# A change to a kernel

A Trainium2 kernel in raw Bass. Each change is traced through the code before it is run; then its result is given, and at the end why.

## The inputs

From the reference program:

~~~python
kernel_name = 'mk_dlrm_tower_d1_rec_r8_07d3df'
~~~

The reference program's inputs, by name, type and shape:

~~~text
dense_ctx: float32 [512, 16]
ids: int32 [512, 27]
tbl_0: float32 [1250, 128]
tbl_1: float32 [125000, 128]
tbl_2: float32 [1000, 128]
tbl_3: float32 [1000, 128]
tbl_4: float32 [12500, 128]
tbl_5: float32 [1250, 128]
tbl_6: float32 [1250, 128]
tbl_7: float32 [1250, 128]
tbl_8: float32 [12500, 128]
tbl_9: float32 [1250, 128]
tbl_10: float32 [1250, 128]
tbl_11: float32 [12500, 128]
tbl_12: float32 [1000, 128]
tbl_13: float32 [1250, 128]
tbl_14: float32 [12500, 128]
tbl_15: float32 [12500, 128]
tbl_16: float32 [1000, 128]
tbl_17: float32 [1000, 128]
tbl_18: float32 [12500, 128]
tbl_19: float32 [1000, 128]
tbl_20: float32 [12500, 128]
tbl_21: float32 [12500, 128]
tbl_22: float32 [1250, 128]
tbl_23: float32 [1250, 128]
tbl_24: float32 [1000, 128]
tbl_25: float32 [1000, 128]
tbl_26: float32 [1250, 128]
W_top1: float32 [367, 512]
b_top1: float32 [512]
W_top2: float32 [512, 256]
b_top2: float32 [256]
W_top3: float32 [256, 1]
~~~

## The kernel

This version passes the check below.

~~~python
import concourse.bass as bass
import concourse.mybir as mybir
from contextlib import ExitStack
F32 = mybir.dt.float32
F32R = mybir.dt.float32r
I32 = mybir.dt.int32
ALU = mybir.AluOpType
ACT = mybir.ActivationFunctionType
P = 128
BATCH, D, DENSE = 512, 128, 16
H1, H2 = 512, 256
ROWS = [1250, 125000, 1000, 1000, 12500, 1250, 1250, 1250, 12500, 1250, 1250, 12500, 1000, 1250,
        12500, 12500, 1000, 1000, 12500, 1000, 12500, 12500, 1250, 1250, 1000, 1000, 1250]
NF = len(ROWS)
BLOCKS = BATCH // P
TP = 125
SMALL = [f for f in range(NF) if ROWS[f] == 1000] + [f for f in range(NF) if ROWS[f] == 1250][:1]
BIG = [f for f in range(NF) if f not in SMALL]
ORDER = SMALL + BIG
NS = len(SMALL)
CHUNKS = [ROWS[f] // TP for f in SMALL]
MAXCH = max(CHUNKS)
PIECES = [[(0, CHUNKS[t] // 2), (CHUNKS[t] // 2, CHUNKS[t])] if t == 0 else [(0, CHUNKS[t])]
          for t in range(NS)]
PIECE0 = [sum(len(p) for p in PIECES[:t]) for t in range(NS)]
RUN = 4
KINDS = sorted(set(CHUNKS))
DONE = [sum(CHUNKS[:t + 1]) for t in range(NS)]
BYACT = 2
LOWAT = 1
RAWS, SPLITS, HOTS, EBANKS = 3, 2, 10, 3
GROUP = 4
GROUPS = [list(range(q, min(q + GROUP, NF))) for q in range(NS, NF, GROUP)]
EARLY = 2
ALL_GROUPS = range(len(GROUPS))
ND = NF - 1
FOLDS = ND // 2
NPAIR = FOLDS * NF
ZW = NPAIR + DENSE
KCH = [(k, min(P, ZW - k)) for k in range(0, ZW, P)]
LANES = 32
QUADS = P // LANES
GCOLS = LANES // 2 * ND
def pair_rows():
    rows = []
    for k in range(FOLDS):
        for p in range(NF):
            a, b = (p, k + 1) if p <= k else (NF - 1 - p, NF - 1 - k)
            i, j = sorted((ORDER[a], ORDER[b]))
            rows.append(j * (j - 1) // 2 + i)
    return rows + list(range(NPAIR, ZW))
def build(nc, ids, small_ids, tables, dense, w1, b1, w2, b2, w3, out):
    ctx = ExitStack()
    with ctx:
        def sb(name, shape, dt=F32):
            return ctx.enter_context(nc.sbuf_tensor(name, shape, dt))
        def ps(name, shape):
            return ctx.enter_context(nc.psum_tensor(name, shape, F32))
        def sem(name):
            return ctx.enter_context(nc.semaphore(name))
        idx = sb("idx", [P, BLOCKS, NF], I32)
        sids = sb("sids", [TP, RAWS, BATCH], I32)
        raw = sb("raw", [TP, RAWS, MAXCH * D])
        hi = sb("hi", [TP, SPLITS, MAXCH * D], F32R)
        lo = sb("lo", [TP, SPLITS, MAXCH * D], F32R)
        hot = sb("hot", [TP, HOTS, BATCH], F32R)
        square = sb("square", [TP, 2, BATCH])
        negrow = sb("negrow", [TP, len(KINDS), MAXCH])
        rowid = sb("rowid", [TP, len(KINDS), MAXCH])
        ident = sb("ident", [P, P])
        upper = sb("upper", [P, FOLDS, NF])
        got = sb("got", [P, BLOCKS, NF - NS, D])
        et_flat = sb("et_flat", [P, BATCH * NF + LANES - NF])
        et = et_flat[:, 0:BATCH * NF].rearrange("p (b q) -> p b q", q=NF)
        dots = sb("dots", [P, ND, LANES])
        z = sb("z", [P, BLOCKS, ZW])
        zt = sb("zt", [P, len(KCH), P])
        h1t = sb("h1t", [P, H1 // P, P])
        h2t = sb("h2t", [P, H2 // P, P])
        y = sb("y", [P, BLOCKS])
        w1s = sb("w1s", [P, len(KCH), H1])
        w2s = sb("w2s", [P, H1 // P, H2])
        w3s = sb("w3s", [P, H2 // P])
        b1s = sb("b1s", [P, H1 // P])
        b2s = sb("b2s", [P, H2 // P])
        emb = [ps(f"emb{i}", [P, BATCH]) for i in range(EBANKS)]
        gram = ps("gram", [P, 2, 512])
        hid = [ps(f"hid{i}", [P, 2, 256]) for i in range(2)]
        tail = ps("tail", [P, 512])
        zbank = [tail] * (BLOCKS - 1) + [emb[0]]
        hid2 = [tail[:, 0:P], hid[0][:, 0, P:2 * P]]
        def z_lines(c):
            return z[:, c, 0:NPAIR].rearrange("p (k i) -> p k i", i=NF)
        idx_in = sem("idx_in")
        table_in = [sem(f"table_in{n}") for n in range(sum(len(p) for p in PIECES))]
        sids_in = [sem(f"sids_in{t}") for t in range(NS)]
        dense_in = sem("dense_in")
        w1_in, w2_in, vec_in = sem("w1_in"), sem("w2_in"), sem("vec_in")
        filled, consts, rows_made = sem("filled"), sem("consts"), sem("rows_made")
        pad_set = sem("pad_set")
        hi_made, lo_made = sem("hi_made"), sem("lo_made")
        hot_made, act_hot_made, hot_used = sem("hot_made"), sem("act_hot_made"), sem("hot_used")
        squared, warmed = sem("squared"), sem("warmed")
        emb_full, emb_copied = sem("emb_full"), sem("emb_copied")
        gathered = [[sem(f"gathered{c}_{g}") for g in range(len(GROUPS))] for c in range(BLOCKS)]
        gram_full, dots_made = sem("gram_full"), sem("dots_made")
        folded, z_made = sem("folded"), sem("z_made")
        zt_full, zt_copied = sem("zt_full"), sem("zt_copied")
        h1_full, h1_made = sem("h1_full"), sem("h1_made")
        h2_full, h2_made, h2_high_made = sem("h2_full"), sem("h2_made"), sem("h2_high_made")
        y_full, y_copied, y_out = sem("y_full"), sem("y_copied"), sem("y_out")
        block = ctx.enter_context(nc.Block())
        @block.sync
        def _(sp):
            sp.dma_start(idx[:, :, :], ids.rearrange("(p c) f -> p c f", c=BLOCKS)).then_inc(idx_in, 16)
            for t in range(NS):
                if t >= RAWS:
                    sp.wait_ge(hot_used, DONE[t - RAWS])
                sp.dma_start(sids[:, t % RAWS, :], small_ids[t, :].partition_broadcast(TP)).then_inc(sids_in[t], 16)
                for n, (a, b) in enumerate(PIECES[t]):
                    sp.dma_start(raw[:, t % RAWS, a * D:b * D],
                                 tables[SMALL[t]].rearrange("(p c) d -> p (c d)", p=TP)[:, a * D:b * D]
                                 ).then_inc(table_in[PIECE0[t] + n], 16)
                if t == RAWS - 1:
                    sp.dma_start(z[:, :, NPAIR:ZW], dense.rearrange("(p c) d -> p c d", c=BLOCKS)).then_inc(dense_in, 16)
                    for n, (k, rows) in enumerate(KCH):
                        sp.dma_start(w1s[0:rows, n, :], w1[k:k + rows, :]).then_inc(w1_in, 16)
                    sp.dma_start(w2s[:, :, :], w2.rearrange("(k p) m -> p k m", p=P)).then_inc(w2_in, 16)
                    sp.dma_start(w3s[:, :], w3).then_inc(vec_in, 16)
                    sp.dma_start(b1s[:, :], b1).then_inc(vec_in, 16)
                    sp.dma_start(b2s[:, :], b2).then_inc(vec_in, 16)
            sp.wait_ge(y_copied, BLOCKS)
            sp.dma_start(out.rearrange("(p c) o -> p (c o)", c=BLOCKS), y[:, :]).then_inc(y_out, 16)
            sp.wait_ge(y_out, 16)
        @block.gpsimd
        def _(pool):
            for n, ch in enumerate(KINDS):
                nc.gpsimd.iota(rowid[:, n, 0:ch], pattern=[[1, ch]], base=0, channel_multiplier=ch,
                               allow_small_or_imprecise_dtypes=True).then_inc(rows_made, 1)
                nc.gpsimd.iota(negrow[:, n, 0:ch], pattern=[[-1, ch]], base=0, channel_multiplier=-ch,
                               allow_small_or_imprecise_dtypes=True).then_inc(rows_made, 1)
            nc.gpsimd.memset(ident[:, :], 0.0).then_inc(filled, 1)
            nc.gpsimd.memset(upper[:, :, :], 0.0).then_inc(filled, 1)
            pool.wait_ge(filled, 2)
            nc.gpsimd.affine_select(out=ident[:, :], in_=ident[:, :], compare_op=ALU.not_equal, fill=1.0,
                                    base=0, pattern=[[-1, P]], channel_multiplier=1).then_inc(consts, 1)
            nc.gpsimd.affine_select(out=upper[:, :, :], in_=upper[:, :, :], compare_op=ALU.is_ge, fill=1.0,
                                    base=0, pattern=[[1, FOLDS], [-1, NF]], channel_multiplier=0).then_inc(consts, 1)
            pool.wait_ge(idx_in, 16)
            for c in range(BLOCKS):
                for g, slots in enumerate(GROUPS):
                    for q in slots:
                        pool.indirect_dma_start(got[:, c, q - NS, :], None, tables[ORDER[q]][:, :],
                                                bass.IndirectOffsetOnAxis(idx[:, c, ORDER[q]:ORDER[q] + 1], 0)
                                                ).then_inc(gathered[c][g], 16)
        @block.scalar
        def _(act):
            def split_high(t):
                if t >= SPLITS:
                    act.wait_ge(hot_used, DONE[t - SPLITS])
                for n, (a, b) in enumerate(PIECES[t]):
                    act.wait_ge(table_in[PIECE0[t] + n], 16)
                    nc.scalar.activation(hi[:, t % SPLITS, a * D:b * D], raw[:, t % RAWS, a * D:b * D],
                                         ACT.Copy).then_inc(hi_made, 1)
            def copy_small(t):
                act.wait_ge(hot_used, DONE[t])
                nc.scalar.activation(et[:, :, t], emb[t % EBANKS][:, :], ACT.Copy).then_inc(emb_copied, 1)
            def copy_groups(c, which):
                for g in which:
                    n = NS + c * len(GROUPS) + g
                    slots = GROUPS[g]
                    act.wait_ge(emb_full, n - NS + 1)
                    nc.scalar.activation(
                        et[:, c * P:(c + 1) * P, slots[0]:slots[-1] + 1].rearrange("p b q -> p q b"),
                        emb[n % EBANKS][:, 0:len(slots) * P].rearrange("p (q b) -> p q b", b=P),
                        ACT.Copy).then_inc(emb_copied, 1)
            def one_hots(t):
                act.wait_ge(sids_in[t], 16)
                for i in range(BYACT):
                    ch, m = CHUNKS[t] - BYACT + i, BYACT * t + i
                    if m == 0:
                        act.wait_ge(warmed, 1)
                    if m >= 2:
                        act.wait_ge(act_hot_made, m - 1)
                    nc.scalar.activation(square[:, m % 2, :], sids[:, t % RAWS, :], ACT.Square,
                                         bias=negrow[:, KINDS.index(CHUNKS[t]), ch:ch + 1]
                                         ).then_inc(squared, 1)
                for i in range(BYACT):
                    n, m = DONE[t] - BYACT + i, BYACT * t + i
                    act.wait_ge(squared, m + 1)
                    if n >= HOTS:
                        act.wait_ge(hot_used, n - HOTS + 1)
                    nc.scalar.activation(hot[:, n % HOTS, :], square[:, m % 2, :], ACT.Relu,
                                         bias=1.0, scale=-1.0).then_inc(act_hot_made, 1)
            def relu_1(c):
                for half in range(2):
                    act.wait_ge(h1_full, 2 * c + half + 1)
                    for i in range(2):
                        m = 2 * half + i
                        last = nc.scalar.activation(h1t[:, m, :], hid[half][:, i, 0:P], ACT.Relu,
                                                    bias=b1s[:, m:m + 1])
                    last.then_inc(h1_made, 1)
            def relu_2(c):
                act.wait_ge(h2_full, c + 1)
                nc.scalar.activation(h2t[:, 0, :], hid2[0], ACT.Relu, bias=b2s[:, 0:1]).then_inc(h2_made, 1)
            act.wait_ge(rows_made, 2 * len(KINDS))
            nc.scalar.activation(square[:, 0, 0:1], negrow[:, 0, 0:1], ACT.Square).then_inc(warmed, 1)
            split_high(0)
            one_hots(0)
            for t in range(NS):
                if t + 1 < NS:
                    split_high(t + 1)
                    one_hots(t + 1)
                copy_small(t)
            copy_groups(0, ALL_GROUPS)
            act.wait_ge(vec_in, 48)
            for c in range(BLOCKS + 1):
                if c > 0:
                    relu_1(c - 1)
                if c < BLOCKS:
                    act.wait_ge(dots_made, 2 * c + 1)
                    nc.scalar.activation(z_lines(c), dots[:, 0:FOLDS, 0:NF], ACT.Copy).then_inc(folded, 1)
                if c > 0:
                    relu_2(c - 1)
                if c + 1 < BLOCKS:
                    copy_groups(c + 1, ALL_GROUPS)
        @block.vector
        def _(dve):
            nc.vector.memset(et_flat[:, BATCH * NF:], 0.0).then_inc(pad_set, 1)
            dve.wait_ge(rows_made, 2 * len(KINDS))
            for t in range(NS):
                dve.wait_ge(sids_in[t], 16)
                for ch in range(CHUNKS[t] - BYACT):
                    for n, (a, b) in enumerate(PIECES[t]):
                        if ch == a + LOWAT:
                            dve.wait_ge(hi_made, PIECE0[t] + n + 1)
                            nc.vector.tensor_tensor(
                                lo[:, t % SPLITS, a * D:b * D], raw[:, t % RAWS, a * D:b * D],
                                hi[:, t % SPLITS, a * D:b * D].bitcast(F32), ALU.subtract).then_inc(lo_made, 1)
                    n = DONE[t] - CHUNKS[t] + ch
                    if n >= HOTS:
                        dve.wait_ge(hot_used, n - HOTS + 1)
                    nc.vector.tensor_scalar(hot[:, n % HOTS, :], sids[:, t % RAWS, :],
                                            rowid[:, KINDS.index(CHUNKS[t]), ch:ch + 1], None,
                                            ALU.is_equal).then_inc(hot_made, 1)
            def relu_2_high(c):
                dve.wait_ge(h2_full, c + 1)
                nc.vector.tensor_scalar(h2t[:, 1, :], hid2[1], b2s[:, 1:2], 0.0, ALU.add, ALU.max
                                        ).then_inc(h2_high_made, 1)
            def copy_y(c):
                dve.wait_ge(y_full, c + 1)
                nc.vector.tensor_copy(y[:, c:c + 1], tail[:, H2:H2 + 1]).then_inc(y_copied, 1)
            dve.wait_ge(consts, 2)
            dve.wait_ge(vec_in, 48)
            for c in range(BLOCKS):
                dve.wait_ge(gram_full, c + 1)
                if c:
                    dve.wait_ge(z_made, c)
                    dve.wait_ge(folded, c)
                for a, b in ((0, FOLDS), (FOLDS, ND)):
                    nc.vector.transpose(
                        dots[:, a:b, :].rearrange("p j (h g) -> p j h g", h=2),
                        gram[:, :, 0:GCOLS].rearrange("p h (g j) -> p j h g", j=ND)[:, a:b]
                    ).then_inc(dots_made, 1)
                dve.wait_ge(dots_made, 2 * c + 2)
                dve.wait_ge(folded, c + 1)
                nc.vector.copy_predicated(z_lines(c), upper[:, :, :].bitcast(I32),
                                          dots[:, ND - 1:FOLDS - 1:-1, NF - 1::-1]).then_inc(z_made, 1)
                if c:
                    relu_2_high(c - 1)
                if c:
                    copy_y(c - 1)
                dve.wait_ge(zt_full, c + 1)
                full = len(KCH) - 1
                nc.vector.tensor_copy(zt[:, 0:full, :].rearrange("p n b -> p (n b)"),
                                      zbank[c][:, 0:full * P]).then_inc(zt_copied, 1)
                nc.vector.tensor_copy(zt[0:KCH[-1][1], full, :],
                                      zbank[c][0:KCH[-1][1], full * P:(full + 1) * P]).then_inc(zt_copied, 1)
            relu_2_high(BLOCKS - 1)
            copy_y(BLOCKS - 1)
        @block.tensor
        def _(pe):
            def look_up(t):
                bank = emb[t % EBANKS]
                if t >= EBANKS:
                    pe.wait_ge(emb_copied, t - EBANKS + 1)
                for n, (a, b) in enumerate(PIECES[t]):
                    for r in range(a, b, RUN):
                        chunks = range(r, min(r + RUN, b))
                        if r == a:
                            pe.wait_ge(hi_made, PIECE0[t] + n + 1)
                        for ch in chunks:
                            act_ch = ch - (CHUNKS[t] - BYACT)
                            if act_ch < 0:
                                pe.wait_ge(hot_made, DONE[t] - CHUNKS[t] - BYACT * t + ch + 1)
                            else:
                                pe.wait_ge(act_hot_made, BYACT * t + act_ch + 1)
                            nc.tensor.matmul(bank[:, :], hi[:, t % SPLITS, ch * D:(ch + 1) * D],
                                             hot[:, (DONE[t] - CHUNKS[t] + ch) % HOTS, :],
                                             start=(ch == 0), stop=False)
                        if r == a:
                            pe.wait_ge(lo_made, PIECE0[t] + n + 1)
                        for ch in chunks:
                            nc.tensor.matmul(bank[:, :], lo[:, t % SPLITS, ch * D:(ch + 1) * D],
                                             hot[:, (DONE[t] - CHUNKS[t] + ch) % HOTS, :],
                                             start=False, stop=(ch == CHUNKS[t] - 1)).then_inc(hot_used, 1)
            def transpose_groups(c, which):
                for g in which:
                    n = NS + c * len(GROUPS) + g
                    pe.wait_ge(gathered[c][g], 16 * len(GROUPS[g]))
                    if n >= EBANKS:
                        pe.wait_ge(emb_copied, n - EBANKS + 1)
                    for i, q in enumerate(GROUPS[g]):
                        last = nc.tensor.transpose(emb[n % EBANKS][:, i * P:(i + 1) * P],
                                                   got[:, c, q - NS, :], ident[:, :])
                    last.then_inc(emb_full, 1)
            def some_dots(c, half):
                if half == 0:
                    pe.wait_ge(emb_copied, NS + (c + 1) * len(GROUPS))
                    if c:
                        pe.wait_ge(dots_made, 2 * c)
                for g in range(half * LANES // 2, (half + 1) * LANES // 2):
                    for s in range(QUADS):
                        b = c * P + s * LANES + g
                        last = nc.tensor.matmul(
                            gram[s * LANES:(s + 1) * LANES, half, g % 16 * ND:(g % 16 + 1) * ND],
                            et_flat[:, b * NF:b * NF + LANES], et[:, b, 1:NF], start=True, stop=True)
                if half == 1:
                    last.then_inc(gram_full, 1)
            def transpose_z(c):
                if c == 0:
                    pe.wait_ge(dense_in, 16)
                pe.wait_ge(z_made, c + 1)
                if zbank[c] is not tail:
                    pe.wait_ge(emb_copied, NS + BLOCKS * len(GROUPS))
                elif c:
                    pe.wait_ge(y_copied, c)
                for n, (k, rows) in enumerate(KCH):
                    last = nc.tensor.transpose(zbank[c][0:rows, n * P:(n + 1) * P], z[:, c, k:k + rows],
                                               ident[:, :])
                last.then_inc(zt_full, 1)
            def layer_1(c):
                for half in range(2):
                    if c:
                        pe.wait_ge(h1_made, 2 * (c - 1) + half + 1)
                        if half == 0:
                            pe.wait_ge(h2_high_made, c)
                    for i in range(2):
                        m = 2 * half + i
                        for n, (k, rows) in enumerate(KCH):
                            if m == 0 and n != 1:
                                pe.wait_ge(zt_copied, 2 * c + (n > 0) + 1)
                            last = nc.tensor.matmul(hid[half][:, i, 0:P], w1s[0:rows, n, m * P:(m + 1) * P],
                                                    zt[0:rows, n, :], start=(n == 0), stop=(n == len(KCH) - 1))
                    last.then_inc(h1_full, 1)
            def layer_2(c):
                for half in range(2):
                    pe.wait_ge(h1_made, 2 * c + half + 1)
                    for m in range(H2 // P):
                        for k in range(2 * half, 2 * half + 2):
                            last = nc.tensor.matmul(hid2[m], w2s[:, k, m * P:(m + 1) * P], h1t[:, k, :],
                                                    start=(k == 0), stop=(k == H1 // P - 1))
                last.then_inc(h2_full, 1)
            def layer_3(c):
                pe.wait_ge(h2_made, c + 1)
                pe.wait_ge(h2_high_made, c + 1)
                for k in range(H2 // P):
                    last = nc.tensor.matmul(tail[:, H2:H2 + 1], h2t[:, k, :], w3s[:, k:k + 1],
                                            start=(k == 0), stop=(k == H2 // P - 1))
                last.then_inc(y_full, 1)
            for t in range(NS):
                look_up(t)
            pe.wait_ge(consts, 2)
            pe.wait_ge(pad_set, 1)
            transpose_groups(0, ALL_GROUPS)
            for c in range(BLOCKS + 1):
                if c < BLOCKS:
                    some_dots(c, 0)
                if c == 1:
                    pe.wait_ge(w1_in, 16 * len(KCH))
                    pe.wait_ge(w2_in, 16)
                    pe.wait_ge(vec_in, 48)
                if c > 0:
                    layer_1(c - 1)
                if c < BLOCKS:
                    some_dots(c, 1)
                if c > 0:
                    layer_2(c - 1)
                if c + 1 < BLOCKS:
                    transpose_groups(c + 1, ALL_GROUPS[:EARLY])
                if c > 0:
                    layer_3(c - 1)
                if c + 1 < BLOCKS:
                    transpose_groups(c + 1, ALL_GROUPS[EARLY:])
                if c < BLOCKS:
                    transpose_z(c)
def kernel(**inputs):
    import numpy as np
    import concourse.bacc as bacc
    from concourse.bass_utils import run_bass_kernel_spmd
    given = {name: np.asarray(a) for name, a in inputs.items()}
    ids = given["ids"]
    arrays = {
        "ids": ids,
        "small_ids": ids.reshape(P, BLOCKS, NF).transpose(2, 1, 0).reshape(NF, BATCH)[SMALL],
        "dense": given["dense_ctx"],
        "w1": given["W_top1"][pair_rows()],
        "b1": given["b_top1"].reshape(H1 // P, P).T,
        "w2": given["W_top2"],
        "b2": given["b_top2"].reshape(H2 // P, P).T,
        "w3": given["W_top3"].reshape(H2 // P, P).T,
    }
    for f in range(NF):
        arrays[f"tbl_{f}"] = given[f"tbl_{f}"]
    arrays = {f"in_{k}": np.ascontiguousarray(a) for k, a in arrays.items()}
    nc = bacc.Bacc("TRN2", target_bir_lowering=False, num_devices=1)
    aps = {name[3:]: nc.dram_tensor(name, a.shape, mybir.dt.from_np(a.dtype), kind="ExternalInput").ap()
           for name, a in arrays.items()}
    out = nc.dram_tensor("out_y", (BATCH, 1), F32, kind="ExternalOutput").ap()
    tables = [aps.pop(f"tbl_{f}") for f in range(NF)]
    build(nc, tables=tables, out=out, **aps)
    return run_bass_kernel_spmd(nc, [arrays], core_ids=[0]).results[0]["out_y"]
~~~

## The check

Each version is built for the chip and then run in the instruction-level simulator with its race detector on. The run must end, and the outputs must be finite and agree with the reference within bounds. A version can fail by a data race, a semaphore race, a deadlock, NaN or inf, wrong values, a read of memory that it has not written, or a refusal by the build. The simulator fills memory that was never written with NaN and refuses most reads of bytes that still belong to an earlier tile.

## Change 1, to the kernel above

~~~diff
--- before.py
+++ after.py
@@ -33,6 +33,10 @@
 GROUPS = [list(range(q, min(q + GROUP, NF))) for q in range(NS, NF, GROUP)]
 EARLY = 2
 ALL_GROUPS = range(len(GROUPS))
+EMB_USES = (list(range(NS - 1)) + [(0, g) for g in ALL_GROUPS] + [NS - 1]
+            + [(c, g) for c in range(1, BLOCKS) for g in ALL_GROUPS])
+USE = {what: n for n, what in enumerate(EMB_USES)}
+BLOCK_USES = [NS + (c + 1) * len(GROUPS) for c in range(BLOCKS)]
 ND = NF - 1
 FOLDS = ND // 2
 NPAIR = FOLDS * NF
@@ -164,12 +168,11 @@
                                          ACT.Copy).then_inc(hi_made, 1)
             def copy_small(t):
                 act.wait_ge(hot_used, DONE[t])
-                nc.scalar.activation(et[:, :, t], emb[t % EBANKS][:, :], ACT.Copy).then_inc(emb_copied, 1)
+                nc.scalar.activation(et[:, :, t], emb[USE[t] % EBANKS][:, :], ACT.Copy).then_inc(emb_copied, 1)
             def copy_groups(c, which):
                 for g in which:
-                    n = NS + c * len(GROUPS) + g
-                    slots = GROUPS[g]
-                    act.wait_ge(emb_full, n - NS + 1)
+                    n, slots = USE[c, g], GROUPS[g]
+                    act.wait_ge(emb_full, c * len(GROUPS) + g + 1)
                     nc.scalar.activation(
                         et[:, c * P:(c + 1) * P, slots[0]:slots[-1] + 1].rearrange("p b q -> p q b"),
                         emb[n % EBANKS][:, 0:len(slots) * P].rearrange("p (q b) -> p q b", b=P),
@@ -192,6 +195,9 @@
                         act.wait_ge(hot_used, n - HOTS + 1)
                     nc.scalar.activation(hot[:, n % HOTS, :], square[:, m % 2, :], ACT.Relu,
                                          bias=1.0, scale=-1.0).then_inc(act_hot_made, 1)
+            def fold_first(c):
+                act.wait_ge(dots_made, 2 * c + 1)
+                nc.scalar.activation(z_lines(c), dots[:, 0:FOLDS, 0:NF], ACT.Copy).then_inc(folded, 1)
             def relu_1(c):
                 for half in range(2):
                     act.wait_ge(h1_full, 2 * c + half + 1)
@@ -211,19 +217,21 @@
                 if t + 1 < NS:
                     split_high(t + 1)
                     one_hots(t + 1)
+                if t == NS - 1:
+                    copy_groups(0, ALL_GROUPS)
                 copy_small(t)
-            copy_groups(0, ALL_GROUPS)
+            copy_groups(1, ALL_GROUPS[:-1])
+            fold_first(0)
+            copy_groups(1, ALL_GROUPS[-1:])
             act.wait_ge(vec_in, 48)
-            for c in range(BLOCKS + 1):
-                if c > 0:
-                    relu_1(c - 1)
-                if c < BLOCKS:
-                    act.wait_ge(dots_made, 2 * c + 1)
-                    nc.scalar.activation(z_lines(c), dots[:, 0:FOLDS, 0:NF], ACT.Copy).then_inc(folded, 1)
-                if c > 0:
-                    relu_2(c - 1)
+            for c in range(1, BLOCKS):
+                relu_1(c - 1)
+                fold_first(c)
+                relu_2(c - 1)
                 if c + 1 < BLOCKS:
                     copy_groups(c + 1, ALL_GROUPS)
+            relu_1(BLOCKS - 1)
+            relu_2(BLOCKS - 1)
         @block.vector
         def _(dve):
             nc.vector.memset(et_flat[:, BATCH * NF:], 0.0).then_inc(pad_set, 1)
@@ -268,7 +276,7 @@
                                           dots[:, ND - 1:FOLDS - 1:-1, NF - 1::-1]).then_inc(z_made, 1)
                 if c:
                     relu_2_high(c - 1)
-                if c:
+                if 0 < c < BLOCKS - 1:
                     copy_y(c - 1)
                 dve.wait_ge(zt_full, c + 1)
                 full = len(KCH) - 1
@@ -276,14 +284,16 @@
                                       zbank[c][:, 0:full * P]).then_inc(zt_copied, 1)
                 nc.vector.tensor_copy(zt[0:KCH[-1][1], full, :],
                                       zbank[c][0:KCH[-1][1], full * P:(full + 1) * P]).then_inc(zt_copied, 1)
+                if c == BLOCKS - 1:
+                    copy_y(c - 1)
             relu_2_high(BLOCKS - 1)
             copy_y(BLOCKS - 1)
         @block.tensor
         def _(pe):
             def look_up(t):
-                bank = emb[t % EBANKS]
-                if t >= EBANKS:
-                    pe.wait_ge(emb_copied, t - EBANKS + 1)
+                bank = emb[USE[t] % EBANKS]
+                if USE[t] >= EBANKS:
+                    pe.wait_ge(emb_copied, USE[t] - EBANKS + 1)
                 for n, (a, b) in enumerate(PIECES[t]):
                     for r in range(a, b, RUN):
                         chunks = range(r, min(r + RUN, b))
@@ -306,7 +316,7 @@
                                              start=False, stop=(ch == CHUNKS[t] - 1)).then_inc(hot_used, 1)
             def transpose_groups(c, which):
                 for g in which:
-                    n = NS + c * len(GROUPS) + g
+                    n = USE[c, g]
                     pe.wait_ge(gathered[c][g], 16 * len(GROUPS[g]))
                     if n >= EBANKS:
                         pe.wait_ge(emb_copied, n - EBANKS + 1)
@@ -316,7 +326,7 @@
                     last.then_inc(emb_full, 1)
             def some_dots(c, half):
                 if half == 0:
-                    pe.wait_ge(emb_copied, NS + (c + 1) * len(GROUPS))
+                    pe.wait_ge(emb_copied, BLOCK_USES[c])
                     if c:
                         pe.wait_ge(dots_made, 2 * c)
                 for g in range(half * LANES // 2, (half + 1) * LANES // 2):
@@ -332,7 +342,7 @@
                     pe.wait_ge(dense_in, 16)
                 pe.wait_ge(z_made, c + 1)
                 if zbank[c] is not tail:
-                    pe.wait_ge(emb_copied, NS + BLOCKS * len(GROUPS))
+                    pe.wait_ge(emb_copied, BLOCK_USES[c])
                 elif c:
                     pe.wait_ge(y_copied, c)
                 for n, (k, rows) in enumerate(KCH):
@@ -354,6 +364,8 @@
                                                     zt[0:rows, n, :], start=(n == 0), stop=(n == len(KCH) - 1))
                     last.then_inc(h1_full, 1)
             def layer_2(c):
+                if c:
+                    pe.wait_ge(y_copied, c)
                 for half in range(2):
                     pe.wait_ge(h1_made, 2 * c + half + 1)
                     for m in range(H2 // P):
@@ -368,32 +380,37 @@
                     last = nc.tensor.matmul(tail[:, H2:H2 + 1], h2t[:, k, :], w3s[:, k:k + 1],
                                             start=(k == 0), stop=(k == H2 // P - 1))
                 last.then_inc(y_full, 1)
-            for t in range(NS):
+            for t in range(NS - 1):
                 look_up(t)
             pe.wait_ge(consts, 2)
+            transpose_groups(0, ALL_GROUPS)
+            look_up(NS - 1)
             pe.wait_ge(pad_set, 1)
-            transpose_groups(0, ALL_GROUPS)
-            for c in range(BLOCKS + 1):
-                if c < BLOCKS:
-                    some_dots(c, 0)
-                if c == 1:
-                    pe.wait_ge(w1_in, 16 * len(KCH))
-                    pe.wait_ge(w2_in, 16)
-                    pe.wait_ge(vec_in, 48)
-                if c > 0:
-                    layer_1(c - 1)
-                if c < BLOCKS:
-                    some_dots(c, 1)
-                if c > 0:
-                    layer_2(c - 1)
+            transpose_groups(1, ALL_GROUPS[:EARLY])
+            some_dots(0, 0)
+            transpose_groups(1, ALL_GROUPS[EARLY:-1])
+            some_dots(0, 1)
+            transpose_groups(1, ALL_GROUPS[-1:])
+            transpose_z(0)
+            pe.wait_ge(w1_in, 16 * len(KCH))
+            pe.wait_ge(w2_in, 16)
+            pe.wait_ge(vec_in, 48)
+            for c in range(1, BLOCKS):
+                some_dots(c, 0)
+                layer_1(c - 1)
+                some_dots(c, 1)
+                layer_2(c - 1)
                 if c + 1 < BLOCKS:
                     transpose_groups(c + 1, ALL_GROUPS[:EARLY])
-                if c > 0:
                     layer_3(c - 1)
-                if c + 1 < BLOCKS:
                     transpose_groups(c + 1, ALL_GROUPS[EARLY:])
-                if c < BLOCKS:
                     transpose_z(c)
+                else:
+                    transpose_z(c)
+                    layer_3(c - 1)
+            layer_1(BLOCKS - 1)
+            layer_2(BLOCKS - 1)
+            layer_3(BLOCKS - 1)
 def kernel(**inputs):
     import numpy as np
     import concourse.bacc as bacc
~~~

### Trace

1. Hunks in order.
- Constants: adds `EMB_USES`, `USE`, `BLOCK_USES`, an ordering of the uses of the three `emb` banks.
- ACT `copy_small`, `copy_groups`: bank index now from `USE`; `emb_full` threshold rewritten.
- ACT `fold_first`: the fold into `z` becomes a function.
- ACT main: block 0's groups are copied before small table 8; block 1's around `fold_first(0)`; the loop runs over 1..3, followed by a last `relu_1`/`relu_2`.
- DVE: `copy_y(2)` moves after the last `zt` copies.
- PE `look_up`, `transpose_groups`, `some_dots`, `transpose_z`: banks and `emb_copied` thresholds.
- PE `layer_2`: new `y_copied` wait.
- PE main: new order; `transpose_z(3)` precedes `layer_3(2)`.

2. Constants. Eight tables have 1000 rows and one of 1250 is added, so NS=9, CHUNKS is eight 8s and a 10, DONE=8..64,74. The 18 others give five groups (4,4,4,4,2). EMB_USES: tables 0..7 are uses 0..7, (0,g) 8..12, table 8 is 13, (1,g) 14..18, (2,g) 19..23, (3,g) 24..28. BLOCK_USES=[14,19,24,29]. Slices of `ALL_GROUPS` are ranges; `USE[c, g]` is a tuple key that exists for every pair.

3. Does `emb_copied` count in use order? ACT copies tables 0..7, then at t=8 `copy_groups(0, ALL_GROUPS)`, then `copy_small(8)`, then (1,0..3), the fold (which increments `folded`), (1,4), then blocks 2 and 3. That is exactly uses 0..28. ACT is strict FIFO by the Trainium skill's TensorE page, and only ACT increments this semaphore. PE transposes groups in the order (0,*), (1,*), (2,*), (3,*), so `c * len(GROUPS) + g + 1` gives 1..20 for `emb_full`. Both counts agree.

4. Bank reuse. Use 8 is emb[2] and waits for 6 copies (use 5 freed). Use 11 waits 9, after copy (0,0). Table 8 is use 13, emb[1], waiting for 11: use 10 = (0,2), the last holder of emb[1]. Use 14 waits 12 (use 11). Use 16, emb[1], waits 14, so table 8 has been evacuated. Use 28 waits 26 (use 25). Each wait names use n-3, so no bank is written while being read.

5. Can the moved table 8 deadlock? ACT before the group copies runs `split_high(8)` (hot_used>=56) and `one_hots(8)` for hots 72, 73 (hot_used>=63, 64). Those come from `look_up(7)`, which PE issues before block 0's transposes; it needs emb_copied>=5 and table 7's hots, all issued before. DVE's hots 64..71 need hot_used up to 62. Its `lo` needs `hi_made` of table 8, done at `split_high(8)`. Then PE transposes (0,g), ACT copies them, and `look_up(8)` needs 11 copies while ACT goes on to 13 without needing table 8. `copy_small(8)` waits for 74. Pool's gathers wait only on `idx_in`. No cycle. The `hi`/`lo` slot 0, last used by table 6, is guarded by hot_used>=56, and SP refills raw slot 2 after hot_used>=DONE[5].

6. New overlap: ACT's copies of (1,0..3) now run beside PE's `some_dots(0)`. Do they share `et`? PE's widest read, b=127, covers flat columns 127*27..127*27+31, which ends at 128*27+4: slots 0..4 of b=128. Those are small tables 0..4, written before the wait emb_copied>=14. ACT writes from 128*27+9 upward. The ranges are disjoint, even as bounding ranges. `copy_small(8)`, whose strided write covers all rows, is use 13 and is covered by that same 14. `pad_set` still precedes the dots. The right operand stops at slot 26 of b=127.

7. Prologue progress. PE: (1,0),(1,1) wait for 12 and 13; dots(0,0) for 14; (1,2) for 14, (1,3) for 15; dots(0,1) gives gram_full=1; (1,4) waits for 16. ACT copies (1,0..3) on emb_full 6..9, all issued before dots(0,1) ends, so 16 arrives before `fold_first(0)` is reached. The fold waits dots_made>=1, supplied by DVE after gram_full. DVE then waits folded>=1 and raises z_made=1. ACT copies (1,4) at emb_full 10. PE's `transpose_z(0)` needs z_made 1 and dense. It closes.
DVE's vec_in wait is served by SP at t=2, without dependence on the tail. ACT's `vec_in` wait still precedes its first biased relu; the fold reads no bias. PE waits for weights before `layer_1(0)`.

8. Loop c=1. some_dots(1,0) waits emb_copied 19 and dots_made 2. layer_1(0) waits zt_copied 1, 2; ACT relu_1(0) follows. dots(1,1) feeds DVE, ACT `fold_first(1)` at dots_made 3. layer_2(0) waits h1_made 1, 2; relu_2(0) and relu_2_high(0) feed layer_3(0). Transposes of block 2 wait 17, 18, then 19, 20, 21; the last two come from ACT after relu_2(0), which layer_2(0) already enables. transpose_z(1) needs y_copied 1, given by DVE `copy_y(0)` before it waits on zt_full 2. Loop c=2 is the same with thresholds 24, 22..26 and y_copied 2. `copy_groups(2)` follows `fold_first(1)`, so it follows dots(1).

9. Last trip c=3, with the moved `copy_y(2)`. PE: dots(3,0) at 29, layer_1(2) at h1_made 3, 4, h2_high_made 2, zt_copied 5, 6, dots(3,1), layer_2(2) with y_copied>=2 (`copy_y(1)` ran at DVE c=2), then transpose_z(3) into emb[0] after 29 copies, then layer_3(2) at h2_made 3 and h2_high_made 3. DVE: gram_full 4, z_made 4 after folded 4, relu_2_high(2), zt_full 4, the two copies, then `copy_y(2)` on y_full 3. layer_3(2) depends on nothing DVE does after the high relu, so both finish.
Keeping the old order would have had DVE wait for y_full 3 before zt_full; it is not used here, since `0 < c < BLOCKS - 1` excludes c=3.

10. Is `tail` safe now that y(2) is read late? layer_1(3) writes only hid banks, guarded by h1_made 5, 6 and h2_high_made 3. layer_2(3) writes tail[:,0:128] with start, the same bank as column 256; `pe.wait_ge(y_copied, c)` with c=3 waits for that read. layer_3(2)'s write to tail follows ACT's read of hid2[0] by h2_made 3, and DVE is then reading emb[0], another bank. layer_2(2) follows zt_copied 6, waited in layer_1(2). So no two engines meet in the bank, and column 256 is not disturbed before it is copied.

11. SBUF reuse. DVE's `zt` for c=3 is written after zt_full 4, which PE raises after layer_1(2)'s matmuls; the TensorE page states that matmuls complete in program order. relu_2(3) waits h2_full 4, behind layer_3(2)'s reads of `h2t`. relu_1(3) waits h1_full 7, 8, behind layer_2(2)'s reads of `h1t`. `dots` is rewritten only after z_made c and folded c. `gram` is rewritten after dots_made 2c. SP's final wait for four y_copied is met by copy_y(0..3).

12. New operands: none of a new kind; no allocation changes. Accumulation groups: each emb look-up starts with start=True on a bank whose former contents were evacuated; hid2[1] shares hid[0] only after its first half was read. The values reach the same slots as before.

13. Nothing found. The riskiest access is the late read of tail column 256 for block 2, closed by layer_2's y_copied>=3; next is ACT's early write of block 1 beside dots(0), closed by the column ranges in step 6. The forecast is a pass.

Verdict before the run: it passes the check (chance of passing: 93 in 100).

### Result

The version passed the check.

## Why change 1 passed

A near version failed with a data race:

~~~text
PsumBankConflict: PSUM bank conflict (core 0): PE WRITE(tail) and the earlier DVE READ(tail) both use PSUM bank 7, partitions 0-31, and nothing orders them: the earlier instruction is DVE instruction #93 and engine PE is only synchronized with DVE instructions through #92.
Prior Instruction I-739 : DVE TensorCopy wait:S[y_full]>=3 out=[dt.float32@y_set+2:[[4, 128], [1, 1]]] in=[dt.float32@tail_set+256:[[512, 128], [1, 1]]]  update:S[y_copied]++1
[cut]
~~~

From that version to this one:

~~~diff
--- before.py
+++ after.py
@@ -365,4 +365,6 @@
                     last.then_inc(h1_full, 1)
             def layer_2(c):
+                if c:
+                    pe.wait_ge(y_copied, c)
                 for half in range(2):
                     pe.wait_ge(h1_made, 2 * c + half + 1)
~~~

The easiest place to break is the `tail` bank in the last trip. The change moves `copy_y(2)` on DVE behind the last `zt` copies, so its read of `tail[:, H2:H2 + 1]` now comes late, while PE goes on from `layer_3(2)` to `layer_1(3)` and then `layer_2(3)`, whose `hid2[0]` is `tail[:, 0:P]`, the same bank.

The other waits of `layer_2(3)` do not cover that read: `h1_made` comes from ACT, and the `zt_copied` increments waited for in `layer_1(3)` belong to DVE instructions issued just before `copy_y(2)`. The line that orders the pair is `pe.wait_ge(y_copied, c)` with c=3.

The near version lacks exactly those two added lines. Its message names a PE write of `tail` and the DVE TensorCopy waiting for `y_full` >= 3 that reads `tail` from column 256; PE is synchronized with DVE only through #92, one instruction short of #93. The message's PE instruction is cut; it is likely the first `hid2[0]` matmul of `layer_2(3)`.

The rule is in the PSUM page of the Trainium skill: two engines must not touch one bank and quadrant at once, even at different columns. In the kernel before the change `copy_y(2)` stood before the `zt` copies, so the `zt_copied` wait covered it.

On a chip. No chip run of this version is shown, and a pass in the simulator leaves that open.

The trace in hindsight. The forecast was right. Step 10 decided it: it asked whether the late read of column 256 is safe and closed it with `pe.wait_ge(y_copied, c)` at c=3, the very wait missing in the near version.

Step 5 is loose in one place: the hot_used 56 that `split_high(8)` waits for is already reached at the end of `look_up(6)`, and only 63 and 64 come from `look_up(7)`; nothing turns on it. Its "DVE's hots 64..71 need hot_used up to 62" holds, since 71-10+1=62.



The pass settles, in the simulator, the doubts on table 8's move, the bank order of `USE` and ACT's early block 1 copies beside `some_dots(0, ...)`.

To carry over. When a read of a PSUM bank is moved later on its engine, find the next access, read or write, by another engine to any column of that bank and quadrant and check that some wait covers the moved read itself (its own increment or a later compute instruction's on that engine will do), not merely an earlier instruction of the reading engine.
